# Residual base x + layernorm(x) moved from the Pool engine to the Vector engine, with per-row scale and shift factors

A Trainium2 kernel in raw Bass, reviewed for correctness before it was run.

## The reference

~~~python
import numpy as np
import jax
import jax.numpy as jnp
def _softmax(x, axis=-1):
    return jax.nn.softmax(x, axis=axis)
def _gelu(x):
    return jax.nn.gelu(x, approximate=True)
def _silu(x):
    return jax.nn.silu(x)
def _sigmoid(x):
    return jax.nn.sigmoid(x)
def _layernorm(x, axis=-1, eps=1e-05):
    m = jnp.mean(x, axis=axis, keepdims=True)
    v = jnp.var(x, axis=axis, keepdims=True)
    return (x - m) / jnp.sqrt(v + eps)
def _scatter_add(tgt, idx, src, axis=0):
    return tgt.at[idx].add(src)
def _segment_sum(src, seg, n):
    return jax.ops.segment_sum(src, seg, n)
kernel_name = 'mk_xattn_ffn_d1_seqx_r4_4ec89c'
def setup_inputs(seed: int=0):
    np.random.seed(seed)
    _w = jnp.asarray
    def _rec_inputs():
        import jax
        import jax.numpy as jnp
        _rk = jax.random.key(seed)
        x = 7.22e-05 + 1 * jax.random.normal(jax.random.fold_in(_rk, 1), (16, 128, 256), jnp.float32)
        _lenS = 128 - jax.random.randint(jax.random.fold_in(_rk, 7), (16,), 0, max(1, 128 // 4) + 1, jnp.int32)
        _lenS2 = 128 - jax.random.randint(jax.random.fold_in(_rk, 8), (16,), 0, max(1, 128 // 4) + 1, jnp.int32)
        _ctx_1024P = jax.random.normal(jax.random.fold_in(_rk, 11), (16, 16, 256), jnp.float32)
        _ctx_1024c = jax.random.dirichlet(jax.random.fold_in(_rk, 511), 0.3 * jnp.ones((16,), jnp.float32), (16, 128))
        _ctx_1024t = jnp.einsum('bsk,bkd->bsd', _ctx_1024c, _ctx_1024P)
        _ctx_1024t = _ctx_1024t * jax.lax.rsqrt(jnp.mean(jnp.square(_ctx_1024t)) + 1e-12) * 0.953939
        ctx_1024 = 0.00191187 + 0.999416 * (_ctx_1024t + 0.3 * jax.random.normal(jax.random.fold_in(_rk, 611), (16, 128, 256), jnp.float32))
        return (x, ctx_1024)
    x, ctx_1024 = _rec_inputs()
    def _L0_xattn_setup():
        import jax, jax.numpy as jnp
        import numpy as np
        EPS = 1e-06
        def _rmsnorm(x, w, eps=EPS):
            x32 = x.astype(jnp.float32)
            var = jnp.mean(x32 * x32, axis=-1, keepdims=True)
            return (x32 * jax.lax.rsqrt(var + eps)).astype(x.dtype) * w
        key = jax.random.key(seed)
        ks = jax.random.split(key, 6)
        B, S, K, H = (4, 512, 64, 256)
        return {'hidden_states': jax.random.normal(ks[0], (B, S, H), jnp.float32), 'memory_state': jax.random.normal(ks[1], (B, K, H), jnp.float32), 'q_w': jax.random.normal(ks[2], (H, H), jnp.float32) * (1.0 / np.sqrt(H)), 'k_w': jax.random.normal(ks[3], (H, H), jnp.float32) * (1.0 / np.sqrt(H)), 'norm_w': jnp.ones((H,), jnp.float32), 'gate_w': jax.random.normal(ks[4], (H, H), jnp.float32) * 0.02, 'gate_b': jnp.zeros((H,), jnp.float32)}
    _L0_xattn_all = _L0_xattn_setup()
    _L0_xattn_in = {k: v for k, v in _L0_xattn_all.items() if k in ('q_w', 'k_w', 'norm_w', 'gate_w', 'gate_b')}
    del _L0_xattn_all
    def _L0_ffn_setup():
        import jax, jax.numpy as jnp
        import numpy as np
        S, B, D, E, C, FF = (512, 4, 256, 8, 512, 1024)
        N = S * B
        key = jax.random.key(seed)
        ks = jax.random.split(key, 7)
        return {'hidden_states': jax.random.normal(ks[0], (S, B, D), dtype=jnp.float32), 'combine_weights': jax.random.uniform(ks[1], (N, E), dtype=jnp.float32), 'top_idx': jax.random.randint(ks[2], (C, E), 0, N, dtype=jnp.int64), 'W1': jax.random.normal(ks[3], (E, D, FF), dtype=jnp.float32) * (1.0 / np.sqrt(D)), 'b1': jnp.zeros((E, FF), dtype=jnp.float32), 'W2': jax.random.normal(ks[4], (E, FF, D), dtype=jnp.float32) * (1.0 / np.sqrt(FF)), 'b2': jnp.zeros((E, D), dtype=jnp.float32)}
    _L0_ffn_all = _L0_ffn_setup()
    _L0_ffn_in = {k: v for k, v in _L0_ffn_all.items() if k in ('combine_weights', 'top_idx', 'W1', 'b1', 'W2', 'b2')}
    del _L0_ffn_all
    return {'x': x, 'ctx_1024': ctx_1024, 'L0_xattn_q_w': _L0_xattn_in['q_w'], 'L0_xattn_k_w': _L0_xattn_in['k_w'], 'L0_xattn_norm_w': _L0_xattn_in['norm_w'], 'L0_xattn_gate_w': _L0_xattn_in['gate_w'], 'L0_xattn_gate_b': _L0_xattn_in['gate_b'], 'L0_ffn_combine_weights': _L0_ffn_in['combine_weights'], 'L0_ffn_top_idx': _L0_ffn_in['top_idx'], 'L0_ffn_W1': _L0_ffn_in['W1'], 'L0_ffn_b1': _L0_ffn_in['b1'], 'L0_ffn_W2': _L0_ffn_in['W2'], 'L0_ffn_b2': _L0_ffn_in['b2']}
def reference(x, ctx_1024, L0_xattn_q_w, L0_xattn_k_w, L0_xattn_norm_w, L0_xattn_gate_w, L0_xattn_gate_b, L0_ffn_combine_weights, L0_ffn_top_idx, L0_ffn_W1, L0_ffn_b1, L0_ffn_W2, L0_ffn_b2):
    import jax
    import jax.numpy as jnp
    def _L0_xattn_ref(hidden_states, memory_state, q_w, k_w, norm_w, gate_w, gate_b):
        import jax, jax.numpy as jnp
        import numpy as np
        EPS = 1e-06
        def _rmsnorm(x, w, eps=EPS):
            x32 = x.astype(jnp.float32)
            var = jnp.mean(x32 * x32, axis=-1, keepdims=True)
            return (x32 * jax.lax.rsqrt(var + eps)).astype(x.dtype) * w
        B, S, H = hidden_states.shape
        K = memory_state.shape[1]
        scale = 1.0 / np.sqrt(H)
        normed = _rmsnorm(hidden_states, norm_w)
        v_pool = jnp.concatenate([normed, memory_state], axis=1)
        q = jnp.einsum('bsh,oh->bso', normed, q_w)
        k = jnp.einsum('bth,oh->bto', v_pool, k_w)
        logits = jnp.einsum('bsd,btd->bst', q, k) * scale
        local = jnp.tril(jnp.ones((S, S), bool))
        mask = jnp.concatenate([local, jnp.ones((S, K), bool)], axis=1)
        logits = jnp.where(mask[None], logits, -jnp.inf)
        attn = jax.nn.softmax(logits, axis=-1)
        h_tilde = jnp.einsum('bst,bth->bsh', attn, v_pool)
        alpha = jax.nn.sigmoid(jnp.einsum('bsh,oh->bso', hidden_states, gate_w) + gate_b)
        return (1.0 - alpha) * hidden_states + alpha * h_tilde
    def _L0_ffn_ref(hidden_states, combine_weights, top_idx, W1, b1, W2, b2):
        import jax, jax.numpy as jnp
        import numpy as np
        S, B, D, E, C, FF = (512, 4, 256, 8, 512, 1024)
        N = S * B
        s, b, d = hidden_states.shape
        x = hidden_states.reshape(-1, d)
        tok = top_idx.T
        gathered = x[tok]
        h = jax.nn.gelu(jnp.einsum('ecd,edf->ecf', gathered, W1) + b1[:, None, :])
        out_e = jnp.einsum('ecf,efd->ecd', h, W2) + b2[:, None, :]
        e_ids = jnp.arange(tok.shape[0])[:, None]
        w = combine_weights[tok, e_ids]
        weighted = (out_e * w[..., None]).reshape(-1, d)
        out = jnp.zeros_like(x).at[tok.reshape(-1)].add(weighted)
        return out.reshape(s, b, d)
    x = x + _L0_xattn_ref(_layernorm(x, axis=-1), ctx_1024, L0_xattn_q_w, L0_xattn_k_w, L0_xattn_norm_w, L0_xattn_gate_w, L0_xattn_gate_b)
    x = x + _L0_ffn_ref(_layernorm(x, axis=-1), L0_ffn_combine_weights, L0_ffn_top_idx, L0_ffn_W1, L0_ffn_b1, L0_ffn_W2, L0_ffn_b2)
    return x
_drawn_inputs = setup_inputs
def setup_inputs(seed=0):
    import zlib
    import numpy as np
    out = dict(_drawn_inputs(seed))
    spreads = {'L0_xattn_norm_w': (1.0, 0.6),
     'L0_xattn_gate_b': (0.0, 0.47),
     'L0_ffn_b1': (0.0, 0.1),
     'L0_ffn_b2': (0.0, 0.1)}
    factors = {}
    for name, (base, spread) in spreads.items():
        noise = np.random.default_rng([zlib.crc32(name.encode()), seed]).standard_normal(out[name].shape)
        drawn = base * np.exp(spread * noise) if base else spread * noise
        out[name] = jnp.asarray(drawn.astype(out[name].dtype))
    for name, factor in factors.items():
        out[name] = (out[name] * factor).astype(out[name].dtype)
    return out
~~~

## The kernel before

This version passed the check below.

Parts that the change does not touch are left out, as marked.

~~~python
import concourse.bass as bass
from concourse import mybir
from contextlib import ExitStack
def build_xattn_moe(nc, x_in, ctx_in, q_w, k_w, norm_w, gate_w, gate_b, comb_w, top_idx, W1, b1, W2, b2, out):
    F32, F32R, BF16, I32, U32 = (mybir.dt.float32, mybir.dt.float32r, mybir.dt.bfloat16,
                                 mybir.dt.int32, mybir.dt.uint32)
    ALU, ACT = mybir.AluOpType, mybir.ActivationFunctionType
    ds = bass.ds
    P = 128
    NB, S, H = x_in.shape
    N = NB * S
    KH = H // P
    NPAIR = NB // 2
    SCALE = float(H) ** -0.5
    C, NE = top_idx.shape
    FF = W1.shape[2]
    NF = FF // P
    NT = C // P
    ROW = H + NE
    LN_EPS, RMS_EPS = 1e-5, 1e-6
    PIECE = 512
    W1C = KH * FF
    WC = W1C + NF * H
    X_GROUPS = ((0, 2), (2, 4), (4, 10), (10, NB))
    IDX_PARTS = 8
    NCH = 4
    CH = WC // NCH
    DUP = 1024.0
    SKIP = 4096.0
    MASKED = -1e30
    LAST = 7
    NG = 4
    assert NPAIR == LAST + 1 and NE == LAST + 1
    ctx = ExitStack()
    with ctx:
        def sb(name, shape, dt=F32):
            return ctx.enter_context(nc.sbuf_tensor(name, shape, dt))
        def sem(name):
            return ctx.enter_context(nc.semaphore(name))
        rows_dram = nc.dram_tensor("token_rows", [N, ROW], F32, kind="Internal").ap()
        ident = sb("ident", [P, P])
        causal = sb("causal", [P, 2 * S])
        norm_w_bc = sb("norm_w_bc", [P, 2 * H])
        norm_wT = sb("norm_wT", [P, KH])
        gate_b_bc = sb("gate_b_bc", [P, H])
        M_hi = sb("M_hi", [P, KH, H], F32R)
        M_lo = sb("M_lo", [P, KH, H], F32R)
        gateT_hi = sb("gateT_hi", [P, KH, H], F32R)
        gateT_lo = sb("gateT_lo", [P, KH, H], F32R)
        bias_rows = sb("bias_rows", [NE * NF, P])
        biasT = sb("biasT", [P, NE * NF])
        setup_or_probs = sb("setup_or_probs", [P, 3, KH * H])
        wts = setup_or_probs[:, :, :].rearrange("p n (k h) -> p n k h", k=KH)
        gate_t = setup_or_probs[:, 0, :]
        probs = setup_or_probs[:, 1, :].rearrange("p (b c) -> p b c", b=2)
        probsT = setup_or_probs[:, 2, :].rearrange("p (b j c) -> p b j c", b=2, j=2)
        x_all = sb("x_all", [P, NB * H])
        idx_all = sb("idx_all", [P, NT, NE], I32)
        idx_f = sb("idx_f", [P, NT * NE])
        idx_rows = sb("idx_rows", [P, C * NE], I32)
        x3 = x_all[:, :].rearrange("p (b h) -> p b h", h=H)
        bn6 = sb("bn6", [P, NB, 6])
        mv = sb("mv", [P, NB, 2])
        pow_in = sb("pow_in", [P, 2, NB])
        pow_out = sb("pow_out", [P, 2, NB])
        half_neg = sb("half_neg", [P, 2, NB])
        neg_mean = sb("neg_mean", [P, NB])
        hn_shift = sb("hn_shift", [P, NB])
        rms_t = sb("rms_t", [P, NB])
        rms = sb("rms", [P, NB])
        h = sb("h", [P, 2, 2, H])
        hn_cnat = sb("hn_cnat", [P, 2, 2 * 2 * H])
        normed = sb("normed", [P, 2, 2, H])
        hn = hn_cnat[:, 0, :].rearrange("p (s b h) -> p s b h", s=2, b=2)
        cnat = hn_cnat[:, 1, :].rearrange("p (s b h) -> p s b h", s=2, b=2)
        keysT = sb("keysT", [P, 2, 2, KH, 2 * S])
        hnT_hi = sb("hnT_hi", [P, 2, KH, 2 * S], F32R)
        hnT_lo = sb("hnT_lo", [P, 2, KH, 2 * S], F32R)
        qT = sb("qT", [P, KH, 2 * S])
        diff = sb("diff", [P, 2, H])
        x_plus_h = sb("x_plus_h", [P, 2, 2 * H])
        x2 = sb("x2", [P, 2, 2, H])
        xn2 = sb("xn2", [P, 2, 2, H])
        mx = sb("mx", [P, 2])
        neg_mx = sb("neg_mx", [P, 2])
        rsum = sb("rsum", [P, 2])
        rinv = sb("rinv", [P, 2])
        bn6b = sb("bn6b", [P, 2, 6])
        mv2 = sb("mv2", [P, 2, 2, 2])
        var_eps = sb("var_eps", [P, 2, 2])
        rstd2 = sb("rstd2", [P, 2, 2])
        shift2 = sb("shift2", [P, 2, 2])
        w_raw = sb("w_raw", [P, WC])
        w_hi = sb("w_hi", [P, 2, WC], F32R)
        w_lo = sb("w_lo", [P, 2, WC], F32R)
        x_hi = sb("x_hi", [P, 2, KH, C], F32R)
        x_lo = sb("x_lo", [P, 2, KH, C], F32R)
        g_hi_own = sb("g_hi", [P, 2, C], F32R)
        g_lo_own = sb("g_lo", [P, 2, C], F32R)
        junk = sb("junk", [P, C], BF16)
        total = sb("total", [P, NT])
        factor = sb("factor", [P, NT])
        skip_f = sb("skip_f", [P, NT])
        sidx = sb("sidx", [P, NT], I32)
        xg = x_all[:, 0:2 * NT * ROW].rearrange("p (s t r) -> p s t r", s=2, t=NT)
        accg = x_all[:, 2 * NT * ROW:2 * NT * ROW + NT * H].rearrange("p (t h) -> p t h", h=H)
        seen = normed[:, :, :, :].rearrange("p s b h -> p (s b h)").bitcast(BF16)\
            .rearrange("p (t c) -> p t c", t=NT)
# ... lines 109 to 114 left out
        banks = [ctx.enter_context(nc.psum_tensor(f"bank{i}", [P, 512], F32)) for i in range(8)]
# ... lines 116 to 149 left out
        pow_rdy = sem("x_pow_done")
        x_steps = sem("x_stats_steps")
        hs_rdy = sem("hn_shift_ready")
        h_rdy = sem("h_ready")
        hn_rdy = sem("hn_ready")
        n_rdy = sem("normed_ready")
# ... lines 156 to 177 left out
        mix_rdy = sem("mixed_ready")
        xh_rdy = sem("x_plus_h_ready")
        x2_rdy = sem("x2_ready")
        st2 = sem("x2_stats")
# ... lines 182 to 227 left out
        def has_second_next(pair):
            return not isinstance(pair, int) or pair + 2 < NPAIR
        def has_third_next(pair):
            return not isinstance(pair, int) or pair + 3 < NPAIR
        def steps_of(e):
            if is_first(e):
                return [(0, 0), (1, 0), (0, 1), (1, 1)] + [(f, None) for f in range(2, NF)]
            return [(f, None) for f in range(NF)]
        def steps_before(e):
            return 0 if is_first(e) else NF * e + 2
        def steps_until(e):
            return NF * e + NF + 2
        def side_work(e, j):
            if is_first(e):
                return {0: None, 1: 0, 2: None, 3: 1}.get(j, j - 2)
            return j
        def step_slots(half):
            return slice(0, C) if half is None else slice(half * C // 2, (half + 1) * C // 2)
        def step_tiles(half):
            return range(NT) if half is None else range(half * NT // 2, (half + 1) * NT // 2)
        def x_parts_before(e):
            return 0 if is_first(e) else KH * e + KH
# ... lines 250 to 253 left out
        def w_chunk(e, c):
            if c < KH:
                return W1[ds(e, 1), c * P:(c + 1) * P, :].rearrange("e p f -> p (e f)")
            t = NF // (NCH - KH)
            return W2[ds(e, 1), (c - KH) * t * P:(c - KH + 1) * t * P, :].rearrange("e (f p) d -> p (e f) d", p=P)
        def w_chunk_dst(c):
            dst = w_raw[:, c * CH:(c + 1) * CH]
            return dst if c < KH else dst.rearrange("p (f d) -> p f d", d=H)
        @block.sync
        def _(sp):
            x_v = x_in.rearrange("b s h -> s b h")
            c_v = ctx_in.rearrange("b s h -> s b h")
            def row_broadcast(dst, vec):
                n = vec.shape[0]
                return sp.dma_start(dst, vec.rearrange("(a h) -> a h", a=1).broadcast_to([P, n]))
            def load_x(g, b0, b1_):
                sp.dma_start(x3[:, b0:b1_, :], x_v[:, b0:b1_, :]).then_inc(x_in_s[g], 16)
            def load_ctx(p):
                sp.dma_start(cnat[:, p % 2, :, :], c_v[:, 2 * p:2 * p + 2, :]).then_inc(c_in_s[p % 2], 16)
# ... lines 273 to 286 left out
            load_ctx(1)
            load_x(3, 10, NB)
            for c in range(NCH):
                sp.dma_start(w_chunk_dst(c), w_chunk(0, c)).then_inc(w_in[c], 16)
# ... lines 291 to 302 left out
            load_ctx(2)
            for r in range(NPAIR):
                sp.wait_ge(x2_rdy, r + 1)
                sp.dma_start(out_v[:, 2 * r:2 * r + 2, :], x2[:, r % 2, :, :]).then_inc(x2_out[r % 2], 16)
                if r + 3 < NPAIR:
                    sp.wait_ge(pv_mm, r + 2)
                    load_ctx(r + 3)
# ... lines 310 to 316 left out
                if r + 2 < IDX_PARTS:
                    load_lists(r + 2)
                if r == NPAIR - 1:
                    for t in range(NT):
                        sp.wait_ge(first_rows_in[t], 16)
                if r % 2 == 1:
                    sp.wait_ge(wlo0_rdy, r + 1)
                    sp.dma_start(w_chunk_dst(r // 2), w_chunk(1, r // 2)).then_inc(w_in[r // 2], 16)
            sp.wait_ge(pv_mm, NPAIR)
            row_broadcast(b2_bc, b2.rearrange("e h -> (e h)")).then_inc(b2_in, 16)
            with sp.Fori(2, NE) as e:
# ... lines 328 to 331 left out
        def _(pool):
            g = nc.gpsimd
            g.memset(junk[:, :], 0.0).then_inc(warm_rdy, 1)
            g.memset(ident[:, :], 0.0).then_inc(consts, 1)
            g.memset(half_neg[:, :, :], -0.5).then_inc(consts, 1)
            g.memset(causal[:, :], 0.0).then_inc(consts, 1)
            pool.wait_ge(consts, 3)
            g.affine_select(out=ident[:, :], in_=ident[:, :], compare_op=ALU.not_equal, fill=1.0, base=0,
                            pattern=[[-1, P]], channel_multiplier=1).then_inc(ident_rdy, 1)
            g.affine_select(out=causal[:, 0:S], in_=causal[:, 0:S], compare_op=ALU.is_ge, fill=MASKED, base=0,
                            pattern=[[-1, S]], channel_multiplier=1).then_inc(ident_rdy, 1)
            def x_powers(b0, b1_, n):
                pool.wait_ge(st_x, n)
                g.tensor_tensor(pow_out[:, :, b0:b1_], pow_in[:, :, b0:b1_], half_neg[:, :, b0:b1_], ALU.pow)\
                    .then_inc(pow_rdy, 1)
            def hn_shifts(b0, b1_, powers):
                pool.wait_ge(pow_rdy, powers)
                g.tensor_tensor(hn_shift[:, b0:b1_], neg_mean[:, b0:b1_], pow_out[:, 1, b0:b1_], ALU.mult)\
                    .then_inc(hs_rdy, 1)
            def normed_rows(p, s):
                pool.wait_ge(hn_rdy, 2 * p + 2)
                g.tensor_tensor(normed[:, s, :, :].rearrange("p b h -> p (b h)"),
                                hn[:, s, :, :].rearrange("p b h -> p (b h)"), norm_w_bc[:, :], ALU.mult)\
                    .then_inc(n_rdy, 1)
            x_powers(0, 2, 1)
            x_powers(2, 4, 2)
            pool.wait_ge(nw_in, 32)
            normed_rows(0, 0)
            def rstd(r, s):
                pool.wait_ge(ve_rdy, r + 1)
                g.tensor_tensor(rstd2[:, s, :], var_eps[:, s, :], half_neg[:, 0, 0:2], ALU.pow).then_inc(rstd_rdy, 1)
            def expert0_lo(p):
                pool.wait_ge(whi_rdy, p + 1)
                col = ds(p * PIECE, PIECE)
                g.tensor_tensor(w_lo[:, 0, col], w_raw[:, col], w_hi[:, 0, col].bitcast(F32), ALU.subtract)\
                    .then_inc(wlo0_rdy, 1)
            def attention(p, s, use):
                pool.wait_ge(h_rdy, 2 * p + 2)
                g.tensor_tensor(x_plus_h[:, s, :], x_all[:, ds(p * (2 * H), 2 * H)],
                                h[:, s, :, :].rearrange("p b h -> p (b h)"), ALU.add).then_inc(xh_rdy, 1)
                if is_first(p):
                    x_powers(4, 6, 3)
                    x_powers(6, 10, 3)
                    hn_shifts(6, 10, 4)
                if not is_last(p):
                    if not is_first(p):
                        pool.wait_ge(pv_mm, p)
                        take_waits(pool)
                    normed_rows(p + 1, 1 - s)
                if is_first(p):
                    x_powers(10, NB, 4)
                    hn_shifts(10, NB, 5)
                else:
                    rstd(p - 1, 1 - s)
                if not is_last(p):
                    expert0_lo(p)
            each_pair(pool, attention)
            def last_rstd(b):
                pool.wait_ge(ve_rdy, NPAIR + b)
                g.tensor_tensor(rstd2[:, 1, b:b + 1], var_eps[:, 1, b:b + 1], half_neg[:, 0, 0:1], ALU.pow)\
                    .then_inc(rstd_rdy, 1)
            pool.wait_ge(pv_mm, NPAIR)
            g.memset(seen, 1.0).then_inc(consts, 1)
            for b in range(2):
                last_rstd(b)
            pool.wait_ge(consts, 4)
            for t in range(NT):
                g.affine_select(out=seen[:, t, :], in_=seen[:, t, :], compare_op=ALU.is_ge, fill=DUP, base=-t,
                                pattern=[[1, C]], channel_multiplier=-NT).then_inc(seen_rdy, 1)
            idx = bass.IndirectOffsetOnAxis
            flat = out.rearrange("b s h -> (b s) h")
            def list_of(e, t):
                return idx(idx_all[:, t, e:e + 1].bitcast(U32), 0)
            def gather_rows(e, s):
                for t in range(NT):
                    g.indirect_dma_start(xg[:, s, t, :], None, rows_dram, list_of(e, t)).then_inc(xg_in[s], 16)
            def gather_sums(e):
                for t in range(NT):
                    g.indirect_dma_start(accg[:, t, :], None, flat, list_of(e, t)).then_inc(acc_in, 16)
            def scatter_sums(e):
                for t in range(NT):
                    pool.wait_ge(new_rdy, NT * e + t + 1)
                    take_waits(pool)
                    g.indirect_dma_start(flat, idx(sidx[:, t:t + 1].bitcast(U32), 0), newrow[:, t, :], None,
                                         bounds_check=N - 1, oob_is_err=False).then_inc(scat, 16)
            pool.wait_ge(comb_in, 16)
            for s in range(2):
                pool.wait_ge(xn_out[s], 16 * (NPAIR // 2) + 16 + 16 * s)
                pool.wait_ge(x2_out[s], 16 * (NPAIR // 2) + 16)
            pool.wait_ge(idx_in, 16)
            for t in range(NT):
                g.indirect_dma_start(xg[:, 0, t, :], None, rows_dram, list_of(0, t)).then_inc(first_rows_in[t], 16)
            gather_rows(1, 1)
            def expert(e, s):
                if e > 0:
                    scatter_sums(e - 1)
                    pool.wait_ge(scat, 16 * NT * e)
                    take_waits(pool)
                gather_sums(e)
                if e + 2 < NE:
                    pool.wait_ge(fac_rdy, e + 1)
                    take_waits(pool)
                    gather_rows(e + 2, s)
            for e in range(NE):
                expert(e, e % 2)
            scatter_sums(LAST)
            pool.wait_ge(scat, 16 * NT * NE)
        @block.scalar
        def _(act):
# ... lines 441 to 473 left out
            def normalised_x2(r, s, use):
                act.wait_ge(xn_out[s], 16 * use + 16)
                act.wait_ge(shift_rdy, r + 1)
                for b in range(2):
                    if is_last(r):
                        act.wait_ge(shift_rdy, NPAIR + b)
                    a.activation(xn2[:, s, b, :], x2[:, s, b, :], ACT.Identity, bias=shift2[:, s, b:b + 1],
                                 scale=rstd2[:, s, b:b + 1]).then_inc(xn_rdy, 1)
            def hn_rows(p, s):
# ... lines 483 to 485 left out
                for b in range(2):
                    a.activation(hn[:, s, b, :], x_all[:, ds((2 * p + b) * H, H)], ACT.Identity,
                                 bias=hn_shift[:, ds(2 * p + b, 1)], scale=pow_out[:, 1, ds(2 * p + b, 1)])\
                        .then_inc(hn_rdy, 1)
            def expert0_hi(p):
                col = ds(p * PIECE, PIECE)
                a.copy(w_hi[:, 0, col], w_raw[:, col]).then_inc(whi_rdy, 1)
            def attention(p, s, use):
# ... lines 494 to 518 left out
            normalised_x2(LAST, 1, 3)
            expert0_hi(NPAIR - 1)
            act.wait_ge(setup_mm, 4)
            a.copy(biasT[:, :], banks[0][:, 0:NE * NF]).then_inc(setup_ev, 1)
# ... lines 523 to 532 left out
            def expert(e, s, use):
                for j, (f, half) in enumerate(steps_of(e)):
                    c = step_slots(half)
                    act.wait_ge(up_mm, steps_before(e) + j + 1)
                    bias = biasT[:, ds(e * NF + f, 1)]
                    if is_last(e) and j == NF - 1:
                        for part in range(2):
# ... lines 540 to 549 left out
                    part = side_work(e, j)
                    if part is not None and not is_last(e):
                        if part % 2 == 0:
                            act.wait_ge(w_in[part // 2], 16 * e + 32)
# ... lines 554 to 557 left out
            each_item(act, expert)
        @block.vector
        def _(dve):
            v = nc.vector
            steps = [0]
            def x_stats(b0, b1_, group):
                dve.wait_ge(x_in_s[group], 16)
                for b in range(b0, b1_):
                    v.bn_stats(bn6[:, b, :], x3[:, b, :]).then_inc(x_steps, 1)
                steps[0] += b1_ - b0
                dve.wait_ge(x_steps, steps[0])
                for b in range(b0, b1_):
                    v.bn_aggr(mv[:, b, :], bn6[:, b, :]).then_inc(x_steps, 1)
                steps[0] += b1_ - b0
            def x_variances(b0, b1_):
                dve.wait_ge(x_steps, steps[0])
                v.tensor_scalar(neg_mean[:, b0:b1_], mv[:, b0:b1_, 0], -1.0, None, ALU.mult)
                v.tensor_scalar(pow_in[:, 0, b0:b1_], mv[:, b0:b1_, 1], LN_EPS, None, ALU.add)
                v.tensor_scalar(pow_in[:, 1, b0:b1_], mv[:, b0:b1_, 1], 1.0 + RMS_EPS, LN_EPS * RMS_EPS,
                                ALU.mult, ALU.add).then_inc(st_x, 1)
            def x_rms(b0, b1_, n):
                dve.wait_ge(pow_rdy, n)
                v.tensor_tensor(rms_t[:, b0:b1_], pow_in[:, 1, b0:b1_], pow_out[:, 1, b0:b1_], ALU.mult)\
                    .then_inc(x_steps, 1)
                steps[0] += 1
                dve.wait_ge(x_steps, steps[0])
                v.tensor_tensor(rms[:, b0:b1_], rms_t[:, b0:b1_], pow_out[:, 0, b0:b1_], ALU.mult)\
                    .then_inc(x_steps, 1)
                steps[0] += 1
            mvf = mv[:, :, :].rearrange("p b c -> p (b c)")
            def hn_rows(p, s):
                for b in range(2):
                    v.tensor_scalar(hn[:, s, b, :], x_all[:, ds((2 * p + b) * H, H)], mvf[:, ds(4 * p + 2 * b, 1)],
                                    pow_out[:, 1, ds(2 * p + b, 1)], ALU.subtract, ALU.mult).then_inc(hn_rdy, 1)
            def h_rows(p, s, reused=True):
                if reused:
                    dve.wait_ge(xh_rdy, p - 1)
                    dve.wait_ge(diff_rdy, 2 * p - 2)
                for b in range(2):
                    v.tensor_scalar(h[:, s, b, :], x_all[:, ds((2 * p + b) * H, H)], mvf[:, ds(4 * p + 2 * b, 1)],
                                    pow_out[:, 0, ds(2 * p + b, 1)], ALU.subtract, ALU.mult).then_inc(h_rdy, 1)
            def M_low(m):
                dve.wait_ge(setup_ev, m + 1)
                v.scalar_tensor_tensor(M_lo[:, m, :], ps_log[m], norm_wT[:, m:m + 1], M_hi[:, m, :].bitcast(F32),
                                       ALU.mult, ALU.subtract).then_inc(setup_lo, 1)
            def hnT_low(p, s):
                dve.wait_ge(nT_ev, 2 * p + 2)
                v.tensor_tensor(hnT_lo[:, s, :, :], ps_hnT.rearrange("p k b t -> p k (b t)"),
                                hnT_hi[:, s, :, :].bitcast(F32), ALU.subtract).then_inc(hnT_lo_rdy, 1)
            x_stats(0, 2, 0)
            x_variances(0, 2)
            dve.wait_ge(pow_rdy, 1)
            hn_rows(0, 0)
            h_rows(0, 0, False)
            dve.wait_ge(nwT_in, 16)
            M_low(0)
            hnT_low(0, 0)
            M_low(1)
            x_stats(2, 4, 1)
            x_variances(2, 4)
            dve.wait_ge(pow_rdy, 2)
            hn_rows(1, 1)
            h_rows(1, 1, False)
            x_rms(0, 4, 2)
            x_stats(4, 10, 2)
            x_variances(4, 10)
            dve.wait_ge(ident_rdy, 2)
            dve.wait_ge(setup_ev, 3)
            v.tensor_tensor(gateT_lo[:, :, :], ps_gate, gateT_hi[:, :, :].bitcast(F32), ALU.subtract)\
                .then_inc(setup_lo, 1)
            def finish_diff(p, s):
                for b in range(2):
                    if b == 0:
                        dve.wait_ge(pv_mm, p + 1)
                        dve.wait_ge(ri_rdy, p + 1)
                    v.scalar_tensor_tensor(diff[:, b, :], ps_pv[:, b, :], rinv[:, b:b + 1], h[:, s, b, :],
                                           ALU.mult, ALU.subtract).then_inc(diff_rdy, 1)
            def mix(p):
                dve.wait_ge(tanh_rdy, p + 1)
                dve.wait_ge(diff_rdy, 2 * p + 2)
                d = diff[:, :, :].rearrange("p b h -> p (b h)")
                v.scalar_tensor_tensor(d, gate_t, 1.0, d, ALU.add, ALU.mult).then_inc(mix_rdy, 1)
            def residual(p, s, use):
                dve.wait_ge(mix_rdy, p + 1)
                dve.wait_ge(xh_rdy, p + 1)
                dve.wait_ge(x2_out[s], 16 * use + 16)
                v.scalar_tensor_tensor(x2[:, s, :, :].rearrange("p b h -> p (b h)"),
                                       diff[:, :, :].rearrange("p b h -> p (b h)"), 0.5, x_plus_h[:, s, :],
                                       ALU.mult, ALU.add).then_inc(x2_rdy, 1)
            def stats2(p, s):
                dve.wait_ge(x2_rdy, p + 1)
                for b in range(2):
                    v.bn_stats(bn6b[:, b, :], x2[:, s, b, :]).then_inc(st2, 1)
            def aggr2(p, s):
                for b in range(2):
                    dve.wait_ge(st2, 4 * p + b + 1)
                    take_waits(dve)
                    v.bn_aggr(mv2[:, s, b, :], bn6b[:, b, :]).then_inc(st2, 1)
                dve.wait_ge(st2, 4 * p + 4)
                v.tensor_scalar(var_eps[:, s, :], mv2[:, s, :, 1], LN_EPS, None, ALU.add).then_inc(ve_rdy, 1)
            def shift(r, s):
                dve.wait_ge(rstd_rdy, r + 1)
                v.scalar_tensor_tensor(shift2[:, s, :], mv2[:, s, :, 0], -1.0, rstd2[:, s, :], ALU.mult, ALU.mult)\
                    .then_inc(shift_rdy, 1)
            def attention(p, s, use):
                last_use = use if s == 1 else use - 1
                if not is_first(p):
                    finish_diff(p - 1, 1 - s)
                    dve.wait_ge(pT_mm, p)
                for b in range(2):
                    dve.wait_ge(log_mm, 2 * p + b + 1)
                    take_waits(dve)
                    v.tensor_tensor_reduce(out=probs[:, b, :], in0=ps_log[b], in1=causal[:, :], scale=1.0,
                                           scalar=-3.0e38, op0=ALU.add, op1=ALU.max, accum_out=mx[:, b:b + 1])\
                        .then_inc(log_rdy, 1)
                for b in range(2):
                    dve.wait_ge(log_rdy, 2 * p + b + 1)
                    v.tensor_scalar(neg_mx[:, b:b + 1], mx[:, b:b + 1], -SCALE, None, ALU.mult).then_inc(neg_rdy, 1)
                if not is_first(p):
                    mix(p - 1)
                    residual(p - 1, 1 - s, last_use)
                else:
                    hnT_low(1, 1)
                    dve.wait_ge(n_rdy, 1)
                    dve.wait_ge(pow_rdy, 3)
                    hn_rows(2, 0)
                if isinstance(p, int) and p == X_GROUPS[-1][0] // 2:
                    x_rms(10, NB, 5)
                dve.wait_ge(gate_mm, p + 1)
                if isinstance(p, int):
                    dve.wait_ge(x_steps, steps[0])
                if is_first(p):
                    dve.wait_ge(gb_in, 16)
                else:
                    dve.wait_ge(mix_rdy, p)
                for b in range(2):
                    v.scalar_tensor_tensor(gate_t[:, b * H:(b + 1) * H], ps_gate[:, b, :], rms[:, ds(2 * p + b, 1)],
                                           gate_b_bc[:, :], ALU.mult, ALU.add).then_inc(gate_rdy, 1)
                if is_first(p):
                    x_stats(10, NB, 3)
                else:
                    stats2(p - 1, 1 - s)
                if has_second_next(p):
                    hnT_low(p + 2, s)
                if is_first(p):
                    x_variances(10, NB)
                else:
                    aggr2(p - 1, 1 - s)
                    if not is_last(p):
                        h_rows(p + 1, 1 - s)
                dve.wait_ge(exp_rdy, 2 * p + 2)
                v.reciprocal(rinv[:, :], rsum[:, :]).then_inc(ri_rdy, 1)
                if is_first(p):
                    x_rms(4, 10, 4)
                    dve.wait_ge(x_steps, steps[0])
                elif not is_last(p):
                    shift(p - 1, 1 - s)
                    dve.wait_ge(pow_rdy, 5)
            each_pair(dve, attention)
            dve.wait_ge(idx_in, 16)
            v.tensor_copy(idx_f[:, :], idx_all[:, :, :].rearrange("p t e -> p (t e)")).then_inc(idx_rdy, 1)
            last_s = (NPAIR - 1) % 2
            def last_pair_mixed(b):
                if b == 0:
                    dve.wait_ge(last_pv_half, 1)
                else:
                    dve.wait_ge(pv_mm, NPAIR)
                v.scalar_tensor_tensor(diff[:, b, :], ps_pv_last[b], rinv[:, b:b + 1], h[:, last_s, b, :],
                                       ALU.mult, ALU.subtract).then_inc(last_steps, 1)
                dve.wait_ge(last_steps, 2 * b + 1)
                v.scalar_tensor_tensor(diff[:, b, :], gate_t[:, b * H:(b + 1) * H], 1.0, diff[:, b, :],
                                       ALU.add, ALU.mult).then_inc(last_steps, 1)
                dve.wait_ge(last_steps, 2 * b + 2)
                v.scalar_tensor_tensor(x2[:, last_s, b, :], diff[:, b, :], 0.5, x_plus_h[:, last_s, b * H:(b + 1) * H],
                                       ALU.mult, ALU.add).then_inc(last_half if b == 0 else x2_rdy, 1)
            def last_pair_variance(b):
                if b == 0:
                    dve.wait_ge(last_half, 1)
                else:
                    dve.wait_ge(x2_rdy, NPAIR)
                v.bn_stats(bn6b[:, b, :], x2[:, last_s, b, :]).then_inc(st2, 1)
                dve.wait_ge(st2, 4 * LAST + 2 * b + 1)
                v.bn_aggr(mv2[:, last_s, b, :], bn6b[:, b, :]).then_inc(st2, 1)
                dve.wait_ge(st2, 4 * LAST + 2 * b + 2)
                v.tensor_scalar(var_eps[:, last_s, b:b + 1], mv2[:, last_s, b, 1:2], LN_EPS, None, ALU.add)\
                    .then_inc(ve_rdy, 1)
            def last_pair_shift(b):
                dve.wait_ge(rstd_rdy, NPAIR + b)
                v.scalar_tensor_tensor(shift2[:, last_s, b:b + 1], mv2[:, last_s, b, 0:1], -1.0,
                                       rstd2[:, last_s, b:b + 1], ALU.mult, ALU.mult).then_inc(shift_rdy, 1)
            dve.wait_ge(mix_rdy, NPAIR - 1)
            dve.wait_ge(ri_rdy, NPAIR)
            dve.wait_ge(tanh_rdy, NPAIR)
            dve.wait_ge(xh_rdy, NPAIR)
            dve.wait_ge(x2_out[last_s], 16 * (NPAIR // 2))
            last_pair_mixed(0)
            last_pair_variance(0)
            shift(NPAIR - 2, 1 - last_s)
            last_pair_mixed(1)
            last_pair_shift(0)
            last_pair_variance(1)
            last_pair_shift(1)
            last_piece = slice((NPAIR - 1) * PIECE, NPAIR * PIECE)
            dve.wait_ge(whi_rdy, NPAIR)
            dve.wait_ge(wlo0_rdy, NPAIR - 1)
            v.tensor_tensor(w_lo[:, 0, last_piece], w_raw[:, last_piece], w_hi[:, 0, last_piece].bitcast(F32),
                            ALU.subtract).then_inc(wlo0_rdy, 1)
            def first_x_lo(half):
                for k in range(KH):
                    c = step_slots(half)
                    dve.wait_ge(xhi_rdy, KH * half + k + 1)
                    v.tensor_tensor(x_lo[:, 0, k, c], ps_xT0[half][k], x_hi[:, 0, k, c].bitcast(F32), ALU.subtract)\
                        .then_inc(xlo_rdy, 1)
            first_x_lo(0)
            def x_lo_part(e, s):
                for k in range(KH):
                    dve.wait_ge(xhi_rdy, x_parts_before(e) + k + 1)
                    v.tensor_tensor(x_lo[:, s, k, :], ps_xT[k][:, :], x_hi[:, s, k, :].bitcast(F32), ALU.subtract)\
                        .then_inc(xlo_rdy, 1)
            def add_bias(e, tiles):
                dve.wait_ge(acc_in, 16 * NT * (e + 1))
                dve.wait_ge(fac_rdy, e + 1)
                for t in tiles:
                    v.scalar_tensor_tensor(accg[:, t, :], b2_bc[:, ds(e * H, H)], factor[:, t:t + 1], accg[:, t, :],
                                           ALU.mult, ALU.add).then_inc(accb_rdy, 1)
            def new_sums(e, tiles):
                dve.wait_ge(accb_rdy, NT * e + NT)
                for t in tiles:
                    dve.wait_ge(out_mm, NT * e + t + 1)
                    v.scalar_tensor_tensor(newrow[:, t, :], ps_down[t], factor[:, t:t + 1],
                                           accg[:, t, :], ALU.mult, ALU.add).then_inc(new_rdy, 1)
            TOTALS_AT = (1, 2, 3, 4)
            rows_by_expert = idx_rows[:, :].rearrange("p (c e) -> p e c", e=NE)
            def slot_total(e, t):
                v.scalar_tensor_tensor(junk[:, :], rows_by_expert[:, ds(e, 1), :].rearrange("p a c -> p (a c)"),
                                       idx_f[:, ds(t * NE + e, 1)], seen[:, t, :], ALU.is_equal, ALU.mult,
                                       accum_out=total[:, t:t + 1]).then_inc(tot_rdy, 1)
            def expert(e, s, use):
                for j, (f, half) in enumerate(steps_of(e)):
# ... lines 797 to 814 left out
                    part = side_work(e, j)
                    if part is None:
                        continue
                    if not is_last(e):
# ... lines 819 to 835 left out
                    if part == NF - 3:
                        dve.wait_ge(tot_rdy, NT * e + NT)
                        v.tensor_tensor(factor[:, :], total[:, :],
                                        xg[:, s, :, ds(e + H, 1)].rearrange("p t a -> p (t a)"), ALU.mult)\
                            .then_inc(fac_rdy, 1)
                        v.tensor_scalar(skip_f[:, :], total[:, :], DUP, SKIP, ALU.is_ge, ALU.mult).then_inc(skip_rdy, 1)
                        dve.wait_ge(skip_rdy, e + 1)
                        if not is_first(e):
                            dve.wait_ge(scat, 16 * NT * e)
                        v.tensor_tensor(sidx[:, :], skip_f[:, :],
                                        idx_f[:, :].rearrange("p (t e) -> p t e", e=NE)[:, :, ds(e, 1)]
                                        .rearrange("p t a -> p (t a)"), ALU.add).then_inc(sidx_rdy, 1)
                        if is_first(e):
                            dve.wait_ge(b2_in, 16)
# ... lines 850 to 857 left out
        def _(pe):
# ... lines 859 to 1011 left out
            for s in range(2):
                pe.wait_ge(xn_out[s], 16 * (NPAIR // 2) + 16 + 16 * s)
            keep_warm(8)
            for t in range(NT):
# ... lines 1016 to 1045 left out
_INS = ['x', 'ctx_1024', 'L0_xattn_q_w', 'L0_xattn_k_w', 'L0_xattn_norm_w', 'L0_xattn_gate_w', 'L0_xattn_gate_b',
        'L0_ffn_combine_weights', 'L0_ffn_top_idx', 'L0_ffn_W1', 'L0_ffn_b1', 'L0_ffn_W2', 'L0_ffn_b2']
def kernel(**inputs):
# ... lines 1049 to 1054 left out
    for name in _INS:
        a = _np.ascontiguousarray(inputs[name])
        arrays[f"in_{name}_dram"] = a
        args.append(nc.dram_tensor(f"in_{name}_dram", a.shape, _mybir.dt.from_np(a.dtype), kind="ExternalInput").ap())
    args.append(nc.dram_tensor("out_0_dram", inputs["x"].shape, _mybir.dt.float32, kind="ExternalOutput").ap())
# ... lines 1060 to 1063 left out
~~~

## The change

The sum x + h, which the attention residual needs, is taken off GpSimd and computed on VectorE straight from x. Since h = (x - mean) * rstd, the sum equals x * (1 + rstd) + (-mean * rstd), so each row needs one `tensor_scalar` with two per-partition scalars. `xh_factors` prepares those scalars for each group of batches, and `x_plus_h_rows` applies them one pair ahead of use. Pool no longer waits for `h_rdy`, and the `xh_rdy` waits move from one count per pair to two.

~~~diff
--- before.py
+++ after.py
@@ -67,8 +67,10 @@
         neg_mean = sb("neg_mean", [P, NB])
         hn_shift = sb("hn_shift", [P, NB])
         rms_t = sb("rms_t", [P, NB])
         rms = sb("rms", [P, NB])
+        xh_scale = sb("xh_scale", [P, NB])
+        xh_shift = sb("xh_shift", [P, NB])
         h = sb("h", [P, 2, 2, H])
         hn_cnat = sb("hn_cnat", [P, 2, 2 * 2 * H])
         normed = sb("normed", [P, 2, 2, H])
         hn = hn_cnat[:, 0, :].rearrange("p (s b h) -> p s b h", s=2, b=2)
@@ -365,11 +367,8 @@
                 col = ds(p * PIECE, PIECE)
                 g.tensor_tensor(w_lo[:, 0, col], w_raw[:, col], w_hi[:, 0, col].bitcast(F32), ALU.subtract)\
                     .then_inc(wlo0_rdy, 1)
             def attention(p, s, use):
-                pool.wait_ge(h_rdy, 2 * p + 2)
-                g.tensor_tensor(x_plus_h[:, s, :], x_all[:, ds(p * (2 * H), 2 * H)],
-                                h[:, s, :, :].rearrange("p b h -> p (b h)"), ALU.add).then_inc(xh_rdy, 1)
                 if is_first(p):
                     x_powers(4, 6, 3)
                     x_powers(6, 10, 3)
                     hn_shifts(6, 10, 4)
@@ -590,13 +589,22 @@
                     v.tensor_scalar(hn[:, s, b, :], x_all[:, ds((2 * p + b) * H, H)], mvf[:, ds(4 * p + 2 * b, 1)],
                                     pow_out[:, 1, ds(2 * p + b, 1)], ALU.subtract, ALU.mult).then_inc(hn_rdy, 1)
             def h_rows(p, s, reused=True):
                 if reused:
-                    dve.wait_ge(xh_rdy, p - 1)
                     dve.wait_ge(diff_rdy, 2 * p - 2)
                 for b in range(2):
                     v.tensor_scalar(h[:, s, b, :], x_all[:, ds((2 * p + b) * H, H)], mvf[:, ds(4 * p + 2 * b, 1)],
                                     pow_out[:, 0, ds(2 * p + b, 1)], ALU.subtract, ALU.mult).then_inc(h_rdy, 1)
+            def xh_factors(b0, b1_):
+                v.tensor_scalar(xh_scale[:, b0:b1_], pow_out[:, 0, b0:b1_], 1.0, None, ALU.add).then_inc(x_steps, 1)
+                v.tensor_tensor(xh_shift[:, b0:b1_], neg_mean[:, b0:b1_], pow_out[:, 0, b0:b1_], ALU.mult)\
+                    .then_inc(x_steps, 1)
+                steps[0] += 2
+            def x_plus_h_rows(p, s):
+                for b in range(2):
+                    v.tensor_scalar(x_plus_h[:, s, b * H:(b + 1) * H], x_all[:, ds((2 * p + b) * H, H)],
+                                    xh_scale[:, ds(2 * p + b, 1)], xh_shift[:, ds(2 * p + b, 1)],
+                                    ALU.mult, ALU.add).then_inc(xh_rdy, 1)
             def M_low(m):
                 dve.wait_ge(setup_ev, m + 1)
                 v.scalar_tensor_tensor(M_lo[:, m, :], ps_log[m], norm_wT[:, m:m + 1], M_hi[:, m, :].bitcast(F32),
                                        ALU.mult, ALU.subtract).then_inc(setup_lo, 1)
@@ -638,9 +646,9 @@
                 d = diff[:, :, :].rearrange("p b h -> p (b h)")
                 v.scalar_tensor_tensor(d, gate_t, 1.0, d, ALU.add, ALU.mult).then_inc(mix_rdy, 1)
             def residual(p, s, use):
                 dve.wait_ge(mix_rdy, p + 1)
-                dve.wait_ge(xh_rdy, p + 1)
+                dve.wait_ge(xh_rdy, 2 * p + 2)
                 dve.wait_ge(x2_out[s], 16 * use + 16)
                 v.scalar_tensor_tensor(x2[:, s, :, :].rearrange("p b h -> p (b h)"),
                                        diff[:, :, :].rearrange("p b h -> p (b h)"), 0.5, x_plus_h[:, s, :],
                                        ALU.mult, ALU.add).then_inc(x2_rdy, 1)
@@ -682,8 +690,9 @@
                     dve.wait_ge(pow_rdy, 3)
                     hn_rows(2, 0)
                 if isinstance(p, int) and p == X_GROUPS[-1][0] // 2:
                     x_rms(10, NB, 5)
+                    xh_factors(10, NB)
                 dve.wait_ge(gate_mm, p + 1)
                 if isinstance(p, int):
                     dve.wait_ge(x_steps, steps[0])
                 if is_first(p):
@@ -700,16 +709,22 @@
                 if has_second_next(p):
                     hnT_low(p + 2, s)
                 if is_first(p):
                     x_variances(10, NB)
+                    xh_factors(0, 4)
+                    dve.wait_ge(x_steps, steps[0])
+                    x_plus_h_rows(0, 0)
+                    x_plus_h_rows(1, 1)
                 else:
                     aggr2(p - 1, 1 - s)
                     if not is_last(p):
                         h_rows(p + 1, 1 - s)
+                        x_plus_h_rows(p + 1, 1 - s)
                 dve.wait_ge(exp_rdy, 2 * p + 2)
                 v.reciprocal(rinv[:, :], rsum[:, :]).then_inc(ri_rdy, 1)
                 if is_first(p):
                     x_rms(4, 10, 4)
+                    xh_factors(4, 10)
                     dve.wait_ge(x_steps, steps[0])
                 elif not is_last(p):
                     shift(p - 1, 1 - s)
                     dve.wait_ge(pow_rdy, 5)
@@ -747,9 +762,9 @@
                                        rstd2[:, last_s, b:b + 1], ALU.mult, ALU.mult).then_inc(shift_rdy, 1)
             dve.wait_ge(mix_rdy, NPAIR - 1)
             dve.wait_ge(ri_rdy, NPAIR)
             dve.wait_ge(tanh_rdy, NPAIR)
-            dve.wait_ge(xh_rdy, NPAIR)
+            dve.wait_ge(xh_rdy, 2 * NPAIR)
             dve.wait_ge(x2_out[last_s], 16 * (NPAIR // 2))
             last_pair_mixed(0)
             last_pair_variance(0)
             shift(NPAIR - 2, 1 - last_s)
~~~

## The check

The check is the build for the chip, then a run in the instruction-level simulator with its race detector on. The run must end, and the outputs must be finite and agree with the reference within bounds. The ways it can end:

A. it passes
B. a data race: two accesses to the same memory (SBUF, PSUM or DRAM) that nothing orders, a PSUM bank conflict among them
C. a semaphore race: a wait that different increments can meet, or an increment or clear that is not ordered with a wait and can change what the wait sees
D. deadlock or hang: instructions wait on each other for ever, whether the build finds the cycle, the simulator stops, or the run times out
E. NaN or inf turns up in an output or on the way
F. wrong values: finite, but they differ from the reference by more than the check allows
G. a read of memory that was never written or still holds another tile's data, or an access out of bounds
H. the build refuses the kernel: no space, an operand or instruction that the hardware rules do not allow, or a check of the builder such as low-precision accumulation
I. the chip stops the program with an error

## The review, before the run

**xh_scale and xh_shift: who writes, who reads, when (least trust).** Both are new `[P, NB]` tensors written only by `xh_factors`, in three places:
- `xh_factors(0, 4)` in the first trip, before `x_plus_h_rows(0, 0)` and `x_plus_h_rows(1, 1)`. These read columns 0..3, which is covered.
- `xh_factors(4, 10)` at the end of the first trip, followed by `dve.wait_ge(x_steps, steps[0])`. Columns 4..9 serve pairs 2, 3 and 4.
- `xh_factors(10, NB)` under `p == X_GROUPS[-1][0] // 2`, which is 10 // 2 = 5. Columns 10..15 are therefore written in trip 5.

The reader is `x_plus_h_rows(p + 1, 1 - s)`, one pair ahead. Trip 1 reads columns 4, 5; trip 2 reads 6, 7; trip 3 reads 8, 9; trip 4 reads 10, 11. Trip 4 comes before trip 5 in the same Vector queue, so `xh_scale[:, 10:12]` and `xh_shift[:, 10:12]` have no writer yet.

The placement was copied from `x_rms(10, NB, 5)`. That was right for `rms`, because the gate reads `rms[:, ds(2 * p + b, 1)]` for the current pair. `h_rows(p + 1, ...)` also looks ahead, but it reads `pow_out` and `mvf`, which are ready through `dve.wait_ge(pow_rdy, 5)`. Only the new factors are late.

No earlier instruction fills these columns, and nothing aliases them in the code shown. The simulator holds NaN there. Pair 5's `x_plus_h` becomes NaN, `residual(5, ...)` puts it in `x2`, and it reaches `out` and the token rows. Pairs 6 and 7 read columns 12..15 after trip 5 and are sound. Whether `p` is an integer or a loop register in trip 4 does not matter.

**Race view of the same place.** The read in trip 4 and the write in trip 5 are on one in-order engine, read first. That is not a race, only a missing value: `finish_diff` in trip 5 first waits for `ri_rdy` >= 5, which the `reciprocal` after the read in trip 4 raises.

**xh_rdy counts.** There are two increments per pair. Pairs 0 and 1 come from trip 0, pairs 2..7 from trips 1..6: 16 in all. `residual` waits for 2p + 2, and the tail waits for `2 * NPAIR` = 16. They match.

**x_plus_h slots.** Trip p writes slot 1 - s for pair p + 1, after `residual(p - 1, 1 - s)` has read that slot on the same engine. Safe, because `stats2(p - 1, 1 - s)` in between waits for `x2_rdy` >= p, which that `residual` raises.

**Inputs of the factors.** `pow_out[:, 0, 0:4]` is covered by the earlier `pow_rdy` 2 wait, 4..9 by `x_rms(4, 10, 4)`, and 10..15 by `x_rms(10, NB, 5)`. `neg_mean` precedes the `st_x` increment that Pool waited for, so `pow_rdy` covers it too.

**x_steps.** Two increments per `xh_factors` and `steps[0] += 2`. Each call is followed by a wait before its own later readers. Only Vector increments it. Safe.

**Dropped waits.** Pool no longer reads `h`, so removing `xh_rdy` from `h_rows` is sound; `finish_diff` and, for the last pair, `last_pair_mixed`, both on Vector, are the readers in the code shown. Pool's dropped `h_rdy` wait leaves `st_x`, `hn_rdy`, `pv_mm`, `ve_rdy` and `whi_rdy` guarding its work. `rstd(p - 1)` waits for `ve_rdy` p, later in the Vector queue than `h_rows(p)`. The old `h` read is ordered by the `diff_rdy` wait that `h_rows` keeps.

**x_all reuse as xg.** The gathers wait for `x2_out`, which follows `x2_rdy` and so every `x_plus_h_rows`. Safe.

**Deadlock.** Moving the work removes a Pool/Vector handshake and adds no cross-engine wait.

**Space and operands.** 128 more bytes per partition; the visible tensors total roughly 206 KiB of the about 208 KiB usable, tight but plausible. Both pointer scalars are fp32 `[P, 1]`, and the Trainium skill's VectorE page requires two such scalars to share a dtype.

**Numerics.** The algebra is exact apart from rounding; no cancellation worth noting.

The fault is a read before the first write. It most likely shows as NaN on the way or in the output, though it could be reported as an uninitialised read.

Chances: A 4, B 3, C 1, D 1, E 54, F 3, G 32, H 2, I 0.
Forecast: E.

## The result

The version read memory that it had not written, or went out of bounds.

~~~text
RuntimeError: Attempt to read data for sbuf tensor xh_scale (id: 31) accessed memory that's uninitialized
~~~

## The repair

A later version passed the same check. Against the failing version:

~~~diff
--- before.py
+++ after.py
@@ -706,25 +706,23 @@
                     x_stats(10, NB, 3)
                 else:
                     stats2(p - 1, 1 - s)
                 if has_second_next(p):
                     hnT_low(p + 2, s)
                 if is_first(p):
                     x_variances(10, NB)
                     xh_factors(0, 4)
                     dve.wait_ge(x_steps, steps[0])
-                    x_plus_h_rows(0, 0)
-                    x_plus_h_rows(1, 1)
                 else:
                     aggr2(p - 1, 1 - s)
                     if not is_last(p):
                         h_rows(p + 1, 1 - s)
-                        x_plus_h_rows(p + 1, 1 - s)
+                x_plus_h_rows(p, s)
                 dve.wait_ge(exp_rdy, 2 * p + 2)
                 v.reciprocal(rinv[:, :], rsum[:, :]).then_inc(ri_rdy, 1)
                 if is_first(p):
                     x_rms(4, 10, 4)
                     xh_factors(4, 10)
                     dve.wait_ge(x_steps, steps[0])
                 elif not is_last(p):
                     shift(p - 1, 1 - s)
                     dve.wait_ge(pow_rdy, 5)
~~~

## Which parts matter

Each of these was run through the same check:

- only the part of the repair at lines 715 to 716 (from `x_plus_h_rows(0, 0)`) of the failing version: deadlocked ("DeadlockException: Deadlock detected! / simulate(): machine quiescent with 7 timeline(s) still parked — deadlock: /   core 0 I-227: parked on SemWait { wait: SyncWait { sync_type: semaphore, id: 161, ant_name: Some("x2_var_eps_ready"), wait_mode: sem_ge_reg, wait_value: None, wait_reg: Some("Pool_tmp_214") }, receive_overhead_ns: 35 }")
- only the part of the repair at lines 721 to 721 (from `x_plus_h_rows(p + 1, 1 - s)`) of the failing version: failed with a data race ("RaceCondition: Single-core race (core 0) / WRITE(x_plus_h) without proper synchronization with prior op WRITE(x_plus_h) which is DVE instruction #73, but this WRITE is only synchronized with DVE instructions through #72. / Prior Instruction I-1387 : DVE TensorScalarPtr wait:S[x_stats_steps]>=36 out=[dt.float32@x_plus_h_set:[[1024, 128], [1, 256]]] in=[dt.float32@x_all_set:[[4096, 128], [1, 256]], dt.float32@xh_scale_set:[[16, 128], [1, 1]], dt.float32@xh_shift_set:[[16, 128], [1, 1]]] op0=AluOpType.mult reverse0=False op1=AluOpType.add reverse1=False app")

## Why

**Fault.** `xh_factors` is the only writer of `xh_scale` and `xh_shift`, and `x_plus_h_rows` reads both one pair ahead. The writes are:
- Trip 0: `xh_factors(0, 4)`, then `xh_factors(4, 10)`, each followed by a wait on `x_steps`. Columns 0 to 9 are filled.
- Trip 5: `xh_factors(10, NB)`, under `p == X_GROUPS[-1][0] // 2`, which is 10 // 2 = 5. Columns 10 to 15 are filled.

The read `x_plus_h_rows(p + 1, 1 - s)` uses columns 2(p + 1) and 2(p + 1) + 1. Trips 1, 2 and 3 read 4 to 9. Trip 4 reads 10 and 11, ahead of trip 5 in the same Vector queue. The simulator refuses that read: "xh_scale (id: 31) accessed memory that's uninitialized".

The message prints neither column nor instruction. Trip 4 follows from the code, if `each_pair`, whose body is left out, runs the pairs in order. No other read of `xh_scale` in the code shown precedes its write.

The guard for columns 10 to 15 stands where `x_rms(10, NB, 5)` needs it, because the gate reads `rms` for the current pair. The new read runs a pair earlier.

**Repair.** The replacement at line 721 removes the fault. `x_plus_h_rows(p, s)` reads columns 2p and 2p + 1. Trip 4 now reads 8 and 9. Trip 5 reads 10 and 11 after `xh_factors(10, NB)` and after `dve.wait_ge(x_steps, steps[0])`. The value is really there, so this is a cure. The counts still hold: trips 0 to p - 1 give 2p increments of `xh_rdy`, which is what `residual(p - 1, ...)` in trip p waits for, and eight trips give the tail's 16.

The removal at lines 715 to 716 does not touch the bad read, since those two calls read columns 0 to 3, already written. It is needed because the new call also serves pairs 0 and 1. The runs of parts show that neither half passes alone.

**Line 721 alone: a race.** Trip 0 writes pair 0's rows twice with no wait between. The prior write in the message waits for `x_stats_steps` >= 36. The count of `steps[0]` gives that place:
- `x_stats(0, 2, 0)`: 4
- `x_stats(2, 4, 1)`: 8
- `x_rms(0, 4, 2)`: 10
- `x_stats(4, 10, 2)`: 22
- `x_stats(10, NB, 3)`: 34
- `xh_factors(0, 4)`: 36

So the prior write is the first of `x_plus_h_rows(0, 0)`, and the second, which the message as shown does not print, is by the code the added `x_plus_h_rows(p, s)` with p = 0. The race was reported in trip 0, so this run shows nothing about trip 4.

**Lines 715 to 716 alone: a deadlock.** In Vector's trip 1 the order is `residual(0, ...)`, which waits for `xh_rdy` >= 2, then `aggr2(0, ...)`, which raises `ve_rdy`, then `x_plus_h_rows(2, ...)`. With the two calls gone, nothing raises `xh_rdy` before that last call. Vector waits for an increment later in its own queue. Pool's `rstd(0, ...)` waits for `ve_rdy` >= 1, which `aggr2` never gives; the printed line shows Pool parked on "x2_var_eps_ready", which fits. The line that names `ve_rdy` is left out, and only one of the seven parked timelines is printed. This run does not reach trip 4 either.

**Not settled.** Keeping the read-ahead and writing columns 10 to 15 before trip 4's read might also work; not run.

## On a chip

By the code, it would do harm: Vector would take whatever bytes lie in columns 10 and 11 of `xh_scale` and `xh_shift` as scale and shift, so `x_plus_h`, `x2` and the output rows of batches 10 and 11 would be wrong unless those bytes happened to hold the right factors. Nothing shown says what those bytes hold or that the chip would report the read.

## The review in hindsight

The review found the cause and chose another letter, E, with 32 on G. The deciding step was listing each `xh_factors` range against the columns each trip reads: "Trip 4 comes before trip 5 in the same Vector queue, so `xh_scale[:, 10:12]` and `xh_shift[:, 10:12]` have no writer yet."

The letter went wrong at "The simulator holds NaN there. Pair 5's `x_plus_h` becomes NaN". That assumes the read of unwritten bytes goes through and only its result is objected to. The message shows the read itself being refused, before any result was judged. For a plain Vector read of an SBUF tensor before the first write, the earliest event is the read, and that is G.

One sentence is loose: "Pairs 6 and 7 read columns 12..15 after trip 5". Pair 6's rows are read inside trip 5, later than `xh_factors(10, NB)` in that trip. The conclusion for those pairs stands.

## What to carry to other kernels

When a computation moves to a place that runs one trip ahead, tabulate for each trip the columns it reads against the trip that writes them. A producer placed for current-trip readers may be one trip late for the new reader. When a call moves from the next item to the current one, check which first items the new call now serves and remove the peeled calls for those: keeping them here gave a double write and a race, and removing them without adding the new call gave a deadlock.
